# First version of a hand-synchronised kernel: selective scan, top-2 routing and expert feed-forward on five engines

A Trainium2 kernel in raw Bass, reviewed for correctness before it was run.

## The reference

~~~python
import numpy as np
import jax
import jax.numpy as jnp
def _softmax(x, axis=-1):
    return jax.nn.softmax(x, axis=axis)
def _gelu(x):
    return jax.nn.gelu(x, approximate=True)
def _silu(x):
    return jax.nn.silu(x)
def _sigmoid(x):
    return jax.nn.sigmoid(x)
def _layernorm(x, axis=-1, eps=1e-05):
    m = jnp.mean(x, axis=axis, keepdims=True)
    v = jnp.var(x, axis=axis, keepdims=True)
    return (x - m) / jnp.sqrt(v + eps)
def _scatter_add(tgt, idx, src, axis=0):
    return tgt.at[idx].add(src)
def _segment_sum(src, seg, n):
    return jax.ops.segment_sum(src, seg, n)
kernel_name = 'mk_seq_preln_d1_jaxref_r4_1f2186'
def setup_inputs(seed: int=0):
    np.random.seed(seed)
    _w = jnp.asarray
    def _L0_attn_setup():
        import jax, jax.numpy as jnp
        import numpy as np
        D_INNER, D_STATE, DT_RANK = (512, 16, 128)
        BATCH, SEQ = (2, 512)
        def _selective_scan(u, delta, A, B, C, D):
            dA = jnp.exp(delta[..., None] * A[None, None])
            dBu = (delta * u)[..., None] * B[:, :, None, :]
            def step(h, inp):
                dA_t, dBu_t, C_t = inp
                h = dA_t * h + dBu_t
                y_t = jnp.einsum('bdn,bn->bd', h, C_t)
                return (h, y_t)
            h0 = jnp.zeros((u.shape[0], u.shape[2], A.shape[1]), dtype=u.dtype)
            xs = (jnp.moveaxis(dA, 1, 0), jnp.moveaxis(dBu, 1, 0), jnp.moveaxis(C, 1, 0))
            _, ys = jax.lax.scan(step, h0, xs)
            y = jnp.moveaxis(ys, 0, 1)
            return y + u * D[None, None, :]
        key = jax.random.key(seed)
        ks = jax.random.split(key, 6)
        x = jax.random.normal(ks[0], (BATCH, SEQ, D_INNER), dtype=jnp.float32)
        A_log = jax.random.uniform(ks[1], (D_INNER, D_STATE), minval=-4.0, maxval=-1.0, dtype=jnp.float32)
        D = jnp.ones((D_INNER,), dtype=jnp.float32)
        x_proj_w = jax.random.normal(ks[2], (DT_RANK + 2 * D_STATE, D_INNER), dtype=jnp.float32) / np.sqrt(D_INNER)
        dt_proj_w = jax.random.normal(ks[3], (D_INNER, DT_RANK), dtype=jnp.float32) / np.sqrt(DT_RANK)
        dt_std = DT_RANK ** (-0.5)
        dt_proj_b = jax.random.uniform(ks[4], (D_INNER,), minval=-dt_std, maxval=dt_std, dtype=jnp.float32)
        return {'x': x, 'A_log': A_log, 'D': D, 'x_proj_w': x_proj_w, 'dt_proj_w': dt_proj_w, 'dt_proj_b': dt_proj_b}
    _L0_attn_in = _L0_attn_setup()
    def _L0_ffn_setup():
        import jax, jax.numpy as jnp
        import numpy as np
        TOP_K = 2
        key = jax.random.key(seed)
        ks = jax.random.split(key, 4)
        G, S, F, E, H = (4, 512, 512, 8, 512)
        return {'x': jax.random.normal(ks[0], (G, S, F), dtype=jnp.float32), 'router_logits': jax.random.normal(ks[1], (F, E), dtype=jnp.float32) * 0.02, 'gating_einsum': jax.random.normal(ks[2], (E, 2, H, F), dtype=jnp.float32) * 0.02, 'linear': jax.random.normal(ks[3], (E, H, F), dtype=jnp.float32) * 0.02, 'per_expert_scale': jnp.ones((E,), dtype=jnp.float32), 'router_scale': jnp.ones((F,), dtype=jnp.float32)}
    _L0_ffn_in = _L0_ffn_setup()
    _d = {'L0_attn_x': _L0_attn_in['x'], 'L0_attn_A_log': _L0_attn_in['A_log'], 'L0_attn_D': _L0_attn_in['D'], 'L0_attn_x_proj_w': _L0_attn_in['x_proj_w'], 'L0_attn_dt_proj_w': _L0_attn_in['dt_proj_w'], 'L0_attn_dt_proj_b': _L0_attn_in['dt_proj_b'], 'L0_ffn_router_logits': _L0_ffn_in['router_logits'], 'L0_ffn_gating_einsum': _L0_ffn_in['gating_einsum'], 'L0_ffn_linear': _L0_ffn_in['linear'], 'L0_ffn_per_expert_scale': _L0_ffn_in['per_expert_scale'], 'L0_ffn_router_scale': _L0_ffn_in['router_scale']}
    _x0 = _d['L0_attn_x']
    _d['L0_attn_x'] = jax.random.normal(jax.random.fold_in(jax.random.key(seed), 1), (1, 4096, 512), dtype=_x0.dtype)
    del _x0
    return _d
def reference(L0_attn_x, L0_attn_A_log, L0_attn_D, L0_attn_x_proj_w, L0_attn_dt_proj_w, L0_attn_dt_proj_b, L0_ffn_router_logits, L0_ffn_gating_einsum, L0_ffn_linear, L0_ffn_per_expert_scale, L0_ffn_router_scale):
    def _L0_attn_ref(x, A_log, D, x_proj_w, dt_proj_w, dt_proj_b):
        import jax, jax.numpy as jnp
        import numpy as np
        D_INNER, D_STATE, DT_RANK = (512, 16, 128)
        BATCH, SEQ = (2, 512)
        def _selective_scan(u, delta, A, B, C, D):
            dA = jnp.exp(delta[..., None] * A[None, None])
            dBu = (delta * u)[..., None] * B[:, :, None, :]
            def step(h, inp):
                dA_t, dBu_t, C_t = inp
                h = dA_t * h + dBu_t
                y_t = jnp.einsum('bdn,bn->bd', h, C_t)
                return (h, y_t)
            h0 = jnp.zeros((u.shape[0], u.shape[2], A.shape[1]), dtype=u.dtype)
            xs = (jnp.moveaxis(dA, 1, 0), jnp.moveaxis(dBu, 1, 0), jnp.moveaxis(C, 1, 0))
            _, ys = jax.lax.scan(step, h0, xs)
            y = jnp.moveaxis(ys, 0, 1)
            return y + u * D[None, None, :]
        x_dbl = jnp.einsum('bld,ed->ble', x, x_proj_w)
        delta_r = x_dbl[..., :DT_RANK]
        B = x_dbl[..., DT_RANK:DT_RANK + D_STATE]
        C = x_dbl[..., DT_RANK + D_STATE:]
        delta = jnp.einsum('blr,dr->bld', delta_r, dt_proj_w) + dt_proj_b
        delta = jax.nn.softplus(delta)
        A = -jnp.exp(A_log)
        return _selective_scan(x, delta, A, B, C, D)
    def _L0_ffn_ref(x, router_logits, gating_einsum, linear, per_expert_scale, router_scale):
        import jax, jax.numpy as jnp
        import numpy as np
        TOP_K = 2
        G, S, F = x.shape
        E = router_logits.shape[-1]
        H = linear.shape[1]
        k = TOP_K
        dtype = x.dtype
        var = jnp.mean(jnp.square(x.astype(jnp.float32)), axis=-1, keepdims=True)
        router_input = x * jax.lax.rsqrt(var + 1e-06).astype(dtype)
        root_size = jax.lax.rsqrt(jnp.array(F, dtype=dtype))
        router_input = router_input * root_size * router_scale.astype(dtype)
        logits = jnp.einsum('gsd,de->gse', router_input, router_logits.astype(dtype))
        logits32 = logits.astype(jnp.float32)
        probs = jax.nn.softmax(logits32, axis=-1)
        _, choices = jax.lax.approx_max_k(logits32, k=k)
        indicator = jax.nn.one_hot(choices, E, dtype=probs.dtype).sum(axis=-2)
        renorm = jnp.sum(indicator * probs, axis=-1, keepdims=True)
        renorm = jnp.where(renorm > 0.0, renorm, 1.0)
        weights = probs / renorm
        x_flat = x.reshape((-1, F))
        batch_size = G * S
        choices_flat = choices.ravel()
        xs_order = choices_flat.argsort()
        xs_reverse_argsort = xs_order.argsort()
        xs_indices = jnp.repeat(jnp.arange(batch_size), k)[xs_order]
        sorted_xs = x_flat[xs_indices, :]
        choices_oh = jax.nn.one_hot(choices, num_classes=E, dtype=jnp.int32)
        tokens_per_expert = jnp.sum(choices_oh, axis=(0, 1, 2))
        combine_weights = (choices_oh.astype(jnp.float32) * jnp.expand_dims(weights, axis=2)).sum(axis=-1).astype(weights.dtype)
        w_gate = jnp.transpose(gating_einsum, (0, 3, 1, 2)).reshape(E, F, 2 * H)
        gate_out = jax.lax.ragged_dot(sorted_xs, w_gate.astype(dtype), group_sizes=tokens_per_expert)
        gate_out = gate_out.reshape(gate_out.shape[0], 2, H)
        activation = jax.nn.gelu(gate_out[:, 0, :]) * gate_out[:, 1, :]
        expert_outputs = jax.lax.ragged_dot(activation, linear.astype(dtype), group_sizes=tokens_per_expert)
        expert_indices = jnp.repeat(jnp.arange(E), tokens_per_expert, total_repeat_length=expert_outputs.shape[0])
        expert_outputs = expert_outputs * per_expert_scale.astype(expert_outputs.dtype)[expert_indices, None]
        out = expert_outputs[xs_reverse_argsort].reshape((G, S, k, -1))
        out = jnp.einsum('blkd,blk->bld', out, combine_weights, preferred_element_type=out.dtype)
        return out
    x = L0_attn_x
    x = x + _L0_attn_ref(_layernorm(x, axis=-1), L0_attn_A_log, L0_attn_D, L0_attn_x_proj_w, L0_attn_dt_proj_w, L0_attn_dt_proj_b)
    x = x + _L0_ffn_ref(_layernorm(x, axis=-1), L0_ffn_router_logits, L0_ffn_gating_einsum, L0_ffn_linear, L0_ffn_per_expert_scale, L0_ffn_router_scale)
    return x
_drawn_inputs = setup_inputs
def setup_inputs(seed=0):
    import zlib
    import numpy as np
    out = dict(_drawn_inputs(seed))
    spreads = {'L0_attn_D': (1.0, 0.6),
     'L0_ffn_per_expert_scale': (1.0, 0.6),
     'L0_ffn_router_scale': (1.0, 0.6)}
    factors = {'L0_attn_dt_proj_b': 2.838,
     'L0_ffn_router_logits': 8.0,
     'L0_ffn_gating_einsum': 8.0,
     'L0_ffn_linear': 8.0}
    for name, (base, spread) in spreads.items():
        noise = np.random.default_rng([zlib.crc32(name.encode()), seed]).standard_normal(out[name].shape)
        drawn = base * np.exp(spread * noise) if base else spread * noise
        out[name] = jnp.asarray(drawn.astype(out[name].dtype))
    for name, factor in factors.items():
        out[name] = (out[name] * factor).astype(out[name].dtype)
    return out
~~~

## The kernel

A first version; none has passed the check yet.

The kernel runs a layer-normed selective scan over 4096 tokens in eight chunks of 512. It picks the top two of eight experts per token and scatters rows into per-expert regions in DRAM. It then streams 128-row tiles through the expert weights and accumulates the weighted results onto the residual already stored in `out`. All five engines run their own loops and are ordered only by counted semaphores, with weights, row tiles and result tiles prefetched or double-buffered.

~~~python
from contextlib import ExitStack
import concourse.bass as bass
from concourse import mybir
ALU = mybir.AluOpType
ACT = mybir.ActivationFunctionType
F32 = mybir.dt.float32
F32R = mybir.dt.float32r
I32 = mybir.dt.int32
U32 = mybir.dt.uint32
AX_X = mybir.AxisListType.X
P = 128
LN_EPS = 1e-5
RMS_EPS = 1e-6
def selective_scan_moe_kernel(nc, x, A_log, D, x_proj_T, dt_proj_T, dt_bias, router_logits,
                              expert_weights, expert_scale, router_scale, out):
    T, DM = x.shape
    NS = A_log.shape[1]
    R = dt_proj_T.shape[0]
    E = router_logits.shape[1]
    TOP_K = 2
    H = DM
    KB = DM // P
    CH = 512
    NC = T // CH
    TB = CH // P
    GB = 2
    NG = KB // GB
    UNITS = KB * NS
    UG = UNITS // NG
    REGION = T + P
    TAG = DM
    WCOL = DM + 1
    ROW = DM + 1 + E
    UN = 4
    TILES = -(-((TOP_K * T - E) // P + E) // UN) * UN
    TT = TILES + UN
    WROW = 2 * H + DM
    HR, PR, BR = 8, 4, 3
    ctx = ExitStack()
    with ctx:
        def sb(name, shape, dt=F32):
            return ctx.enter_context(nc.sbuf_tensor(name, shape, dt))
        def ps(name):
            return ctx.enter_context(nc.psum_tensor(name, [P, 512], F32))
        def sem(name):
            return ctx.enter_context(nc.semaphore(name))
        sorted_rows = nc.dram_tensor("sorted_rows", [E * REGION + P, ROW], F32).ap()
        ident = sb("ident", [P, P])
        before = sb("before", [P, P])
        ones = sb("ones", [P, P])
        pick = sb("pick", [64, 2 * NS, P], F32R)
        wx = sb("wx", [P, KB, R])
        wbc = sb("wbc", [P, KB, 64])
        wdt = sb("wdt", [P, DM])
        bdt = sb("bdt", [P, KB])
        a_neg = sb("a_neg", [P, KB, NS])
        d_skip = sb("d_skip", [P, KB])
        rscale = sb("rscale", [P, KB])
        wr = sb("wr", [P, KB, E])
        escale = sb("escale", [P, E])
        iota_e = sb("iota_e", [P, E])
        region_of = sb("region_of", [P, E])
        pad_rows = sb("pad_rows", [P, ROW])
        pid = sb("pid", [P, 1])
        x_in = sb("x_in", [P, TB, DM])
        xn = sb("xn", [P, TB, DM])
        u = sb("u", [P, KB, CH])
        dr = sb("dr", [P, CH])
        bc = sb("bc", [64, CH], F32R)
        delta = sb("delta", [P, KB, CH])
        du = sb("du", [P, KB, CH])
        zabs = sb("zabs", [P, CH])
        soft = sb("soft", [P, 2, CH])
        brep = sb("brep", [P, 2, CH])
        dbu = sb("dbu", [P, BR, CH])
        h = sb("h", [P, HR, CH])
        pick_f = h[0:64].rearrange("p r (m q) -> p (r m) q", q=P)
        prod = sb("prod", [P, PR, CH])
        state = sb("state", [P, UNITS])
        yd = sb("yd", [P, KB, CH])
        x1 = sb("x1", [P, TB, DM])
        rows = sb("rows", [P, TB, ROW])
        x2T = yd[:].rearrange("p b (k t) -> p b k t", t=P)
        sq = sb("sq", [P, DM])
        st6 = sb("st6", [P, TB, 6])
        mv = sb("mv", [P, TB, 2])
        rstd = sb("rstd", [P, TB])
        nmr = sb("nmr", [P, TB])
        var_eps = sb("var_eps", [P, TB])
        neg_half = sb("neg_half", [P, TB])
        msq = sb("msq", [P, TB])
        rrms = sb("rrms", [P, TB])
        lg = sb("lg", [P, TB, E])
        mx = sb("mx", [P, TB, E])
        ix = sb("ix", [P, TB, E], U32)
        ixf = sb("ixf", [P, TB, TOP_K])
        ex = sb("ex", [P, TB, E])
        s1 = sb("s1", [P, TB])
        oh = sb("oh", [P, TOP_K, TB, E])
        chosen = sb("chosen", [P, TB, E])
        seen = sb("seen", [P, TB + 1, E])
        place = sb("place", [P, TB, E])
        slotf = sb("slotf", [P, TOP_K, TB])
        slot = sb("slot", [P, TOP_K, TB], I32)
        tagf = sb("tagf", [P, TB])
        cnt = sb("cnt", [P, E])
        padf = sb("padf", [P, E])
        pad_slot = sb("pad_slot", [P, E], I32)
        t_i = sb("t_i", [P, E], I32)
        nt = sb("nt", [P, E])
        incl = sb("incl", [P, E])
        excl = sb("excl", [P, E])
        zero_e = sb("zero_e", [P, E])
        jrow = sb("jrow", [1, TT])
        w3 = sb("w3", [1, TT, E])
        v3 = sb("v3", [1, TT, E])
        base_e = sb("base_e", [1, E])
        need_e = sb("need_e", [1, E])
        jt = sb("jt", [1, TT])
        t_row = sb("t_row", [1, TT], I32)
        t_exp = sb("t_exp", [1, TT], I32)
        t_load = sb("t_load", [1, TT], I32)
        t_need = sb("t_need", [1, TT], I32)
        e_f = sb("e_f", [1, TT])
        wexp = sb("wexp", [P, 2, KB, WROW])
        xt = sb("xt", [P, UN, ROW])
        xT = xn[:, 0].rearrange("p (k t) -> p k t", t=P)
        aT = xn[:, 1].rearrange("p (k t) -> p k t", t=P)
        act, g_act = xn[:, 2], xn[:, 3]
        cw = sb("cw", [P, UN])
        tag = sb("tag", [P, UN], I32)
        ysb = sb("ysb", [P, 2, DM])
        bank = [ps(f"bank{i}") for i in range(8)]
        y_ps, da_ps, c_ps, b_ps, work = bank[0:2], bank[2:4], bank[4:6], bank[6], bank[7]
        xT_ps, gate_ps, up_ps, aT_ps, o_ps = bank[0], bank[1], bank[2], bank[3], bank[4]
        S = {n: sem(n) for n in (
            "waited_alone pads_placed var_ready var_eps_ready rstd_ready mean_sq_ready rms_ready consts consts_copied weights_in a_exp a_ready wr_ready x_in_done stats_ready xn_ready work_full work_free "
            "bc_hi softplus_ready du_ready z_ready exp_z_ready "
            "b_full b_copied c_full da_ready dbu_ready scan_done prod_ready prod_used state_saved y_taken "
            "x1_stored x2_ready sum_sq sums_ready ex_in ex_ready rows_ready slots_ready rows_out chosen_ready "
            "own_v own_p pads_in counts tables pad_ready pads_out w_in tile_in xT_full xT_ready gu_full "
            "gelu_ready act_ready aT_full aT_ready o_full y_ready tag_ready added cw_ready").split()}
        block = ctx.enter_context(nc.Block())
        def alone(eng):
            eng.sem_inc(S["waited_alone"], 1)
        class Own:
            def __init__(self, eng, name, base=0):
                self.eng, self.sem, self.base, self.k = eng, S[name], base, 0
            def link(self, ins):
                self.k += 1
                ins.then_inc(self.sem, 1)
                self.eng.wait_ge(self.sem, self.base + self.k)
        W_U, W_R, W_BC, W_Z = 0, KB, KB + 1, KB + 2
        W_X1 = W_Z + KB
        W_X2 = W_X1 + TB
        W_LG = W_X2 + TB
        W_RANK = W_LG + 1
        W_ALL = W_RANK + 1
        @block.sync
        def _(sp):
            n = 0
            for dst, src in (
                (wx[:], x_proj_T[:, 0:R].rearrange("(k p) e -> p k e", p=P)),
                (wbc[:, :, 0:32], x_proj_T[:, R:R + 2 * NS].rearrange("(k p) e -> p k e", p=P)),
                (wbc[:, :, 32:64], x_proj_T[:, R:R + 2 * NS].rearrange("(k p) e -> p k e", p=P)),
                (wdt[:], dt_proj_T),
                (bdt[:], dt_bias),
                (a_neg[:], A_log.rearrange("(k p) n -> p k n", p=P)),
                (d_skip[:], D),
                (rscale[:], router_scale),
                (wr[:], router_logits.rearrange("(k p) e -> p k e", p=P)),
                (escale[:], expert_scale.partition_broadcast(P)),
            ):
                sp.dma_start(dst, src).then_inc(S["weights_in"], 16)
                n += 1
            assert n == 10
            sp.wait_ge(S["consts"], 1)
            sp.dma_start(sorted_rows[E * REGION:E * REGION + P, :], pad_rows[:]).then_inc(S["pads_out"], 16)
            sp.dma_start(out[T:T + P, :], pad_rows[:, 0:DM]).then_inc(S["pads_out"], 16)
            with sp.Fori(0, NC) as c:
                sp.wait_ge(S["work_free"], c * W_ALL)
                sp.dma_start(x_in[:], x[bass.ds(c * CH, CH), :].rearrange("(b p) d -> p b d", p=P))\
                  .then_inc(S["x_in_done"], 16)
                sp.wait_ge(S["work_free"], c * W_ALL + W_X2)
                sp.dma_start(out[bass.ds(c * CH, CH), :].rearrange("(b p) d -> p b d", p=P), x1[:])\
                  .then_inc(S["x1_stored"], 16)
            sp.dma_start(wexp[:, 0], expert_weights[0]).then_inc(S["w_in"], 16)
            sp.wait_ge(S["tables"], 1)
            sp.wait_ge(S["rows_out"], NC * TB * TOP_K * 16)
            sp.wait_ge(S["pads_out"], 32)
            sp.wait_ge(S["pads_placed"], 16 * E)
            def load_tile(j, slot_):
                row = sp.value_load(t_row[0:1, bass.ds(j, 1)], min_val=0, max_val=E * REGION)
                sp.dma_start(xt[:, slot_], sorted_rows[bass.ds(row, P), :]).then_inc(S["tile_in"], 16)
            def load_weights(j):
                sp.wait_ge(S["w_in"], j * 16 + 16)
                fresh = sp.value_load(t_load[0:1, bass.ds(j, 1)], min_val=0, max_val=E - 1)
                sp.dma_start(wexp[:, bass.ds(fresh % 2, 1)].rearrange("p a k w -> p (a k w)"),
                             expert_weights[bass.ds(fresh, 1)].rearrange("a p k w -> (a p) (k w)"),
                             cond=fresh > 0).then_inc(S["w_in"], 16)
            for q in range(UN):
                load_tile(q, q)
            with sp.Fori(0, TILES // UN) as turn:
                for q in range(UN):
                    j = turn * UN + q
                    sp.wait_ge(S["o_full"], j)
                    load_weights(j)
                    sp.wait_ge(S["xT_full"], j + 1)
                    sp.wait_ge(S["tag_ready"], j + 1)
                    load_tile(j + UN, q)
            sp.wait_ge(S["w_in"], (TILES + 1) * 16)
            sp.wait_ge(S["tile_in"], TT * 16)
        @block.gpsimd
        def _(gp):
            own = Own(gp, "own_p")
            gp.memset(ident[:], 0.0)
            gp.memset(before[:], 1.0)
            gp.memset(pick_f, 0.0)
            gp.memset(pad_rows[:], 0.0)
            gp.memset(zero_e[:], 0.0)
            gp.memset(neg_half[:], -0.5)
            gp.memset(state[:], 0.0)
            gp.memset(seen[:, TB, :], 0.0)
            own.link(gp.memset(ones[:], 1.0))
            gp.affine_select(out=ident[:], in_=ident[:], compare_op=ALU.not_equal, fill=1.0, base=0,
                             pattern=[[-1, P]], channel_multiplier=1)
            gp.affine_select(out=before[:], in_=before[:], compare_op=ALU.is_gt, fill=0.0, base=0,
                             pattern=[[1, P]], channel_multiplier=-1)
            own.link(gp.affine_select(out=pick_f, in_=pick_f, compare_op=ALU.not_equal, fill=1.0, base=0,
                                      pattern=[[-1, 2 * NS], [0, P]], channel_multiplier=1))
            gp.affine_select(out=pick_f, in_=pick_f, compare_op=ALU.not_equal, fill=1.0, base=-32,
                             pattern=[[-1, 2 * NS], [0, P]], channel_multiplier=1)
            gp.iota(iota_e[:], pattern=[[1, E]], base=0, channel_multiplier=0, allow_small_or_imprecise_dtypes=True)
            gp.iota(region_of[:], pattern=[[REGION, E]], base=0, channel_multiplier=0, allow_small_or_imprecise_dtypes=True)
            gp.iota(pid[:], pattern=[[0, 1]], base=0, channel_multiplier=1, allow_small_or_imprecise_dtypes=True)
            gp.iota(tagf[:], pattern=[[P, TB]], base=0, channel_multiplier=1, allow_small_or_imprecise_dtypes=True)
            gp.iota(jrow[:], pattern=[[1, TT]], base=0, channel_multiplier=0, allow_small_or_imprecise_dtypes=True)
            gp.iota(pad_rows[:, TAG:TAG + 1].bitcast(I32), pattern=[[0, 1]], base=T, channel_multiplier=1)\
              .then_inc(S["consts"], 1)
            def inverse_root(count):
                gp.wait_ge(S["var_ready"], count)
                alone(gp)
                gp.tensor_scalar(var_eps[:], mv[:, :, 1], LN_EPS, None, ALU.add).then_inc(S["var_eps_ready"], 1)
                gp.wait_ge(S["var_eps_ready"], count)
                gp.tensor_tensor(rstd[:], var_eps[:], neg_half[:], ALU.pow).then_inc(S["rstd_ready"], 1)
            with gp.Fori(0, NC) as c:
                inverse_root(c * 2 + 1)
                for i in range(UNITS):
                    g, n, dd = i // UG, i % UG // GB, i % GB
                    b = g * GB + dd
                    if dd == 0:
                        gp.wait_ge(S["b_copied"], c * NG * NS + (g * NS + n + 1))
                    if n == 0:
                        gp.wait_ge(S["du_ready"], c * KB + (b + 1))
                    if i >= BR:
                        gp.wait_ge(S["scan_done"], c * UNITS + (i - BR + 1))
                    gp.tensor_tensor(dbu[:, i % BR], du[:, b], brep[:, n % 2], ALU.mult).then_inc(S["dbu_ready"], 1)
                gp.wait_ge(S["xn_ready"], c * TB + TB)
                inverse_root(c * 2 + 2)
                gp.wait_ge(S["sum_sq"], c * TB + TB)
                alone(gp)
                gp.tensor_scalar(rrms[:], msq[:], 1.0 / DM, RMS_EPS, ALU.mult, ALU.add).then_inc(S["mean_sq_ready"], 1)
                gp.wait_ge(S["mean_sq_ready"], c + 1)
                gp.tensor_tensor(rrms[:], rrms[:], neg_half[:], ALU.pow).then_inc(S["rms_ready"], 1)
                gp.wait_ge(S["slots_ready"], c + 1)
                gp.wait_ge(S["rows_ready"], c + 1)
                alone(gp)
                for b in range(TB):
                    for k in range(TOP_K):
                        gp.indirect_dma_start(out=sorted_rows, out_offset=bass.IndirectOffsetOnAxis(ap=slot[:, k, b:b + 1], axis=0),
                                              in_=rows[:, b, :], in_offset=None).then_inc(S["rows_out"], 16)
            gp.wait_ge(S["pad_ready"], 1)
            for e in range(E):
                gp.indirect_dma_start(out=sorted_rows, out_offset=bass.IndirectOffsetOnAxis(ap=pad_slot[:, e:e + 1], axis=0),
                                      in_=pad_rows[:], in_offset=None).then_inc(S["pads_placed"], 16)
            gp.wait_ge(S["x1_stored"], 16 * NC)
            gp.wait_ge(S["pads_out"], 32)
            with gp.Fori(0, TILES // UN) as turn:
                for q in range(UN):
                    j = turn * UN + q
                    gp.wait_ge(S["tag_ready"], j + 1)
                    gp.wait_ge(S["y_ready"], j + 1)
                    gp.wait_ge(S["added"], j * 16)
                    alone(gp)
                    gp.indirect_dma_start(out=out, out_offset=bass.IndirectOffsetOnAxis(ap=tag[:, q:q + 1], axis=0),
                                          in_=ysb[:, q % 2], in_offset=None, compute_op=ALU.add).then_inc(S["added"], 16)
            gp.wait_ge(S["added"], 16 * TILES)
        @block.scalar
        def _(ac):
            ac.wait_ge(S["weights_in"], 160)
            nc.scalar.activation(a_neg[:], a_neg[:], ACT.Exp).then_inc(S["a_exp"], 1)
            ac.wait_ge(S["a_ready"], 1)
            def take(c, k):
                ac.wait_ge(S["work_full"], c * W_ALL + (k + 1))
            with ac.Fori(0, NC) as c:
                ac.wait_ge(S["stats_ready"], c * 2 + 1)
                for b in range(TB):
                    nc.scalar.activation(xn[:, b], x_in[:, b], ACT.Identity, bias=nmr[:, b:b + 1],
                                         scale=rstd[:, b:b + 1]).then_inc(S["xn_ready"], 1)
                for b in range(KB):
                    take(c, W_U + b)
                    nc.scalar.copy(u[:, b], work[:]).then_inc(S["work_free"], 1)
                take(c, W_R)
                nc.scalar.copy(dr[:], work[:]).then_inc(S["work_free"], 1)
                take(c, W_BC)
                nc.scalar.copy(bc[:], work[0:64, :]).then_inc(S["bc_hi"], 1)
                for b in range(KB):
                    take(c, W_Z + b)
                    ac.wait_ge(S["softplus_ready"], c * KB + b)
                    nc.scalar.activation(zabs[:], work[:], ACT.Abs, bias=bdt[:, b:b + 1]).then_inc(S["z_ready"], 1)
                    nc.scalar.activation(delta[:, b], work[:], ACT.Relu, bias=bdt[:, b:b + 1]).then_inc(S["work_free"], 1)
                    ac.wait_ge(S["z_ready"], c * KB + (b + 1))
                    nc.scalar.activation(zabs[:], zabs[:], ACT.Exp, scale=-1.0).then_inc(S["exp_z_ready"], 1)
                    ac.wait_ge(S["exp_z_ready"], c * KB + (b + 1))
                    if b >= 2:
                        ac.wait_ge(S["du_ready"], c * KB + (b - 1))
                    nc.scalar.activation(soft[:, b % 2], zabs[:], ACT.Ln, bias=1.0).then_inc(S["softplus_ready"], 1)
                for i in range(UNITS + 3):
                    if i < UNITS:
                        g, n, dd = i // UG, i % UG // GB, i % GB
                        b = g * GB + dd
                        if dd == 0:
                            m = g * NS + n
                            ac.wait_ge(S["b_full"], c * NG * NS + (m + 1))
                            if i >= 2 * GB:
                                ac.wait_ge(S["dbu_ready"], c * UNITS + (i - GB))
                            nc.scalar.copy(brep[:, n % 2], b_ps[:]).then_inc(S["b_copied"], 1)
                        if i < KB:
                            ac.wait_ge(S["du_ready"], c * KB + KB)
                        if i >= 2:
                            ac.wait_ge(S["scan_done"], c * UNITS + (i - 1))
                        nc.scalar.activation(da_ps[i % 2][:], delta[:, b], ACT.Exp,
                                             scale=a_neg[:, b, n:n + 1]).then_inc(S["da_ready"], 1)
                    if i >= 6 and (i - 6) % 4 == 0:
                        q = (i - 6) // 4
                        ac.wait_ge(S["scan_done"], c * UNITS + (4 * q + 4))
                        nc.scalar.copy(state[:, 4 * q:4 * q + 4], h[:, 4 * q % HR:4 * q % HR + 4, CH - 1]).then_inc(S["state_saved"], 1)
                ac.wait_ge(S["stats_ready"], c * 2 + 2)
                ac.wait_ge(S["rows_out"], c * (TB * TOP_K * 16))
                for b in range(TB):
                    nc.scalar.activation(rows[:, b, 0:DM], x1[:, b], ACT.Identity, bias=nmr[:, b:b + 1],
                                         scale=rstd[:, b:b + 1]).then_inc(S["x2_ready"], 1)
                for b in range(TB):
                    ac.wait_ge(S["x2_ready"], c * TB + (b + 1))
                    ac.wait_ge(S["sum_sq"], c * TB + b)
                    nc.scalar.activation(sq[:], rows[:, b, 0:DM], ACT.Square,
                                         accum_out=msq[:, b:b + 1]).then_inc(S["sum_sq"], 1)
                for b in range(TB):
                    take(c, W_X2 + b)
                    nc.scalar.copy(x2T[:, b].rearrange("p k t -> p (k t)"), work[:]).then_inc(S["work_free"], 1)
                ac.wait_ge(S["ex_in"], c + 1)
                nc.scalar.activation(ex[:], ex[:], ACT.Exp).then_inc(S["ex_ready"], 1)
            def copy_xT(j):
                ac.wait_ge(S["xT_full"], j + 1)
                nc.scalar.copy(xT.rearrange("p k t -> p (k t)"), xT_ps[:]).then_inc(S["xT_ready"], 1)
            def gelu(j):
                ac.wait_ge(S["gu_full"], j + 1)
                nc.scalar.activation(g_act, gate_ps[:], ACT.Gelu_apprx_tanh).then_inc(S["gelu_ready"], 1)
            def copy_aT(j):
                ac.wait_ge(S["aT_full"], j + 1)
                nc.scalar.copy(aT.rearrange("p k t -> p (k t)"), aT_ps[:]).then_inc(S["aT_ready"], 1)
            def tile(j, prev):
                copy_aT(prev)
                gelu(j)
            copy_xT(0)
            gelu(0)
            copy_xT(1)
            with ac.Fori(0, (TILES - UN) // UN) as turn:
                for q in range(UN):
                    tile(turn * UN + (q + 1), turn * UN + q)
                    copy_xT(turn * UN + (q + 2))
            for j in range(TILES - UN + 1, TILES):
                tile(j, j - 1)
                if j + 1 < TILES:
                    copy_xT(j + 1)
            copy_aT(TILES - 1)
        @block.vector
        def _(dv):
            own = Own(dv, "own_v")
            dv.wait_ge(S["consts"], 1)
            own.link(nc.vector.tensor_copy(pick[:], pick_f))
            dv.wait_ge(S["a_exp"], 1)
            nc.vector.tensor_scalar(a_neg[:], a_neg[:], -1.0, None, ALU.mult).then_inc(S["a_ready"], 1)
            for k in range(KB):
                nc.vector.tensor_scalar(wr[:, k], wr[:, k], rscale[:, k:k + 1], float(DM) ** -0.5, ALU.mult,
                                        ALU.mult).then_inc(S["wr_ready"], 1)
            setup = own.k
            def norm(own, count, src, src_sem, src_count):
                for b in range(TB):
                    if src_sem is not None:
                        dv.wait_ge(src_sem, src_count + b)
                    own.link(nc.vector.bn_stats(st6[:, b], src[:, b]))
                    alone(dv)
                    last = nc.vector.bn_aggr(mv[:, b], st6[:, b])
                last.then_inc(S["var_ready"], 1)
                dv.wait_ge(S["rstd_ready"], count)
                nc.vector.scalar_tensor_tensor(nmr[:], mv[:, :, 0], -1.0, rstd[:], ALU.mult, ALU.mult)\
                  .then_inc(S["stats_ready"], 1)
            PER = 34
            with dv.Fori(0, NC) as c:
                own = Own(dv, "own_v", c * PER + setup)
                def take(k):
                    dv.wait_ge(S["work_full"], c * W_ALL + (k + 1))
                dv.wait_ge(S["x_in_done"], c * 16 + 16)
                norm(own, c * 2 + 1, x_in, None, 0)
                dv.wait_ge(S["bc_hi"], c + 1)
                nc.vector.tensor_tensor(bc[32:64, :], work[32:64, :], bc[32:64, :].bitcast(F32), ALU.subtract)\
                  .then_inc(S["work_free"], 1)
                for b in range(KB):
                    dv.wait_ge(S["softplus_ready"], c * KB + (b + 1))
                    own.link(nc.vector.tensor_tensor(delta[:, b], delta[:, b], soft[:, b % 2], ALU.add))
                    nc.vector.tensor_tensor(du[:, b], delta[:, b], u[:, b], ALU.mult).then_inc(S["du_ready"], 1)
                def scan(i):
                    g, n, dd = i // UG, i % UG // GB, i % GB
                    dv.wait_ge(S["da_ready"], c * UNITS + (i + 1))
                    dv.wait_ge(S["dbu_ready"], c * UNITS + (i + 1))
                    if i >= HR and i % 4 == 0:
                        dv.wait_ge(S["state_saved"], c * (UNITS // 4) + (i // 4 - 1))
                    elif i == 0:
                        dv.wait_ge(S["state_saved"], c * (UNITS // 4))
                    nc.vector.tensor_tensor_scan(h[:, i % HR], da_ps[i % 2][:], dbu[:, i % BR], state[:, i:i + 1],
                                                 ALU.mult, ALU.add).then_inc(S["scan_done"], 1)
                scan(0)
                for i in range(UNITS):
                    g, n, dd = i // UG, i % UG // GB, i % GB
                    if i + 1 < UNITS:
                        scan(i + 1)
                    if dd == 0:
                        dv.wait_ge(S["c_full"], c * NG * NS + (g * NS + n + 1))
                    dv.wait_ge(S["scan_done"], c * UNITS + (i + 1))
                    if i >= PR:
                        dv.wait_ge(S["prod_used"], c * UNITS + (i - PR + 1))
                    nc.vector.tensor_tensor(prod[:, i % PR], h[:, i % HR], c_ps[n % 2][:], ALU.mult)\
                      .then_inc(S["prod_ready"], 1)
                    if i % UG == UG - 1:
                        dv.wait_ge(S["prod_used"], c * UNITS + (i + 1))
                        for q in range(GB):
                            b = g * GB + q
                            nc.vector.scalar_tensor_tensor(yd[:, b], u[:, b], d_skip[:, b:b + 1], y_ps[q][:],
                                                           ALU.mult, ALU.add).then_inc(S["y_taken"], 1)
                for b in range(TB):
                    take(W_X1 + b)
                    if b == 0:
                        dv.wait_ge(S["x1_stored"], c * 16)
                    nc.vector.tensor_tensor(x1[:, b], work[:], x_in[:, b], ALU.add).then_inc(S["work_free"], 1)
                dv.wait_ge(S["xn_ready"], c * TB + TB)
                norm(own, c * 2 + 2, x1, S["work_free"], c * W_ALL + (W_X1 + 1))
                dv.wait_ge(S["rms_ready"], c + 1)
                take(W_LG)
                nc.vector.tensor_tensor(lg[:], work[:, 0:TB * E].rearrange("p (b e) -> p b e", e=E),
                                        rrms[:].unsqueeze(2).broadcast_to([P, TB, E]), ALU.mult).then_inc(S["work_free"], 1)
                dv.wait_ge(S["work_free"], c * W_ALL + (W_LG + 1))
                alone(dv)
                for b in range(TB):
                    last = nc.vector.max(mx[:, b], lg[:, b])
                own.link(last)
                alone(dv)
                for b in range(TB):
                    last = nc.vector.max_index(ix[:, b], mx[:, b], lg[:, b])
                own.link(last)
                nc.vector.tensor_tensor(ex[:], lg[:], mx[:, :, 0:1].broadcast_to([P, TB, E]), ALU.subtract)\
                  .then_inc(S["ex_in"], 1)
                own.link(nc.vector.tensor_copy(ixf[:], ix[:, :, 0:TOP_K]))
                for k in range(TOP_K):
                    last = nc.vector.tensor_tensor(oh[:, k], iota_e[:].unsqueeze(1).broadcast_to([P, TB, E]),
                                                   ixf[:, :, k:k + 1].broadcast_to([P, TB, E]), ALU.is_equal)
                own.link(last)
                own.link(nc.vector.tensor_tensor(chosen[:], oh[:, 0], oh[:, 1], ALU.add))
                own.link(nc.vector.tensor_copy(seen[:, 0], seen[:, TB]))
                for b in range(TB):
                    last = nc.vector.tensor_tensor(seen[:, b + 1], seen[:, b], chosen[:, b], ALU.add)
                    if b < TB - 1:
                        own.link(last)
                last.then_inc(S["chosen_ready"], 1)
                dv.wait_ge(S["ex_ready"], c + 1)
                own.link(nc.vector.tensor_reduce(s1[:], ex[:], axis=AX_X, op=ALU.add))
                own.link(nc.vector.reciprocal(s1[:], s1[:]))
                own.link(nc.vector.tensor_tensor(ex[:], ex[:], s1[:].unsqueeze(2).broadcast_to([P, TB, E]), ALU.mult))
                own.link(nc.vector.tensor_tensor(ex[:], ex[:], chosen[:], ALU.mult))
                own.link(nc.vector.tensor_reduce(s1[:], ex[:], axis=AX_X, op=ALU.add))
                own.link(nc.vector.reciprocal(s1[:], s1[:]))
                own.link(nc.vector.tensor_tensor(ex[:], ex[:], s1[:].unsqueeze(2).broadcast_to([P, TB, E]), ALU.mult))
                dv.wait_ge(S["rows_out"], c * (TB * TOP_K * 16))
                own.link(nc.vector.tensor_tensor(rows[:, :, WCOL:WCOL + E], ex[:],
                                                 escale[:].unsqueeze(1).broadcast_to([P, TB, E]), ALU.mult))
                own.link(nc.vector.tensor_copy(rows[:, :, TAG:TAG + 1].bitcast(I32), tagf[:].unsqueeze(2)))
                nc.vector.tensor_scalar(tagf[:], tagf[:], float(CH), None, ALU.add).then_inc(S["rows_ready"], 1)
                take(W_RANK)
                nc.vector.tensor_tensor(place[:], work[:, 0:TB * E].rearrange("p (b e) -> p b e", e=E),
                                        region_of[:].unsqueeze(1).broadcast_to([P, TB, E]), ALU.add).then_inc(S["work_free"], 1)
                dv.wait_ge(S["work_free"], c * W_ALL + W_ALL)
                for k in range(TOP_K):
                    own.link(nc.vector.tensor_tensor(oh[:, k], oh[:, k], place[:], ALU.mult))
                    own.link(nc.vector.tensor_reduce(slotf[:, k], oh[:, k], axis=AX_X, op=ALU.add))
                nc.vector.tensor_copy(slot[:], slotf[:]).then_inc(S["slots_ready"], 1)
                assert own.k == PER, own.k
            own = Own(dv, "own_v", NC * PER + setup)
            dv.wait_ge(S["counts"], 1)
            own.link(nc.vector.tensor_copy(cnt[:], work[:, 0:E]))
            own.link(nc.vector.tensor_tensor(padf[:], cnt[:], region_of[:], ALU.add))
            own.link(nc.vector.tensor_scalar(padf[:], padf[:], pid[:], None, ALU.add))
            nc.vector.tensor_copy(pad_slot[:], padf[:]).then_inc(S["pad_ready"], 1)
            own.link(nc.vector.tensor_scalar(nt[:], cnt[:], float(P - 1), None, ALU.add))
            own.link(nc.vector.tensor_copy(t_i[:], nt[:]))
            own.link(nc.vector.tensor_scalar(t_i[:], t_i[:], P.bit_length() - 1, None, ALU.arith_shift_right))
            own.link(nc.vector.tensor_copy(nt[:], t_i[:]))
            own.link(nc.vector.tensor_scalar(nt[:], nt[:], 1.0, None, ALU.max))
            own.link(nc.vector.tensor_tensor_scan(incl[:], nt[:], zero_e[:], 0.0, ALU.add, ALU.add))
            own.link(nc.vector.tensor_tensor(excl[:], incl[:], nt[:], ALU.subtract))
            own.link(nc.vector.scalar_tensor_tensor(base_e[:], excl[0:1, :], float(-P), region_of[0:1, :], ALU.mult, ALU.add))
            own.link(nc.vector.memset(need_e[:], 16.0))
            own.link(nc.vector.tensor_scalar(need_e[:, 1:E], excl[0:1, 0:E - 1], 2.0, 16.0, ALU.add, ALU.mult))
            J = jrow[:].unsqueeze(2).broadcast_to([1, TT, E])
            def per_tile(v):
                return v.unsqueeze(1).broadcast_to([1, TT, E])
            own.link(nc.vector.tensor_tensor(w3[:], J, per_tile(incl[0:1, :]), ALU.is_ge))
            own.link(nc.vector.tensor_reduce(e_f[:], w3[:], axis=AX_X, op=ALU.add))
            own.link(nc.vector.tensor_scalar(jt[:], e_f[:], float(E - 1), None, ALU.min))
            own.link(nc.vector.tensor_copy(t_exp[:], jt[:]))
            own.link(nc.vector.tensor_tensor(w3[:], iota_e[0:1, :].unsqueeze(1).broadcast_to([1, TT, E]),
                                             e_f[:].unsqueeze(2).broadcast_to([1, TT, E]), ALU.is_equal))
            own.link(nc.vector.tensor_tensor(v3[:], w3[:], per_tile(need_e[:]), ALU.mult))
            own.link(nc.vector.tensor_reduce(jt[:], v3[:], axis=AX_X, op=ALU.add))
            own.link(nc.vector.tensor_scalar(jt[:], jt[:], 16.0, None, ALU.max))
            own.link(nc.vector.tensor_copy(t_need[:], jt[:]))
            own.link(nc.vector.tensor_scalar(v3[:], J, float(P), None, ALU.mult))
            own.link(nc.vector.tensor_tensor(v3[:], v3[:], per_tile(base_e[:]), ALU.add))
            own.link(nc.vector.tensor_tensor(v3[:], v3[:], w3[:], ALU.mult))
            own.link(nc.vector.tensor_reduce(jt[:], v3[:], axis=AX_X, op=ALU.add))
            own.link(nc.vector.tensor_scalar(e_f[:], e_f[:], float(E), float(E * REGION), ALU.is_equal, ALU.mult))
            own.link(nc.vector.tensor_tensor(jt[:], jt[:], e_f[:], ALU.add))
            own.link(nc.vector.tensor_copy(t_row[:], jt[:]))
            own.link(nc.vector.tensor_tensor(w3[:], J, per_tile(excl[0:1, :]), ALU.is_equal))
            own.link(nc.vector.tensor_scalar(v3[:], iota_e[0:1, :].unsqueeze(1).broadcast_to([1, TT, E]), 1.0, None, ALU.add))
            own.link(nc.vector.tensor_tensor(w3[:], w3[:], v3[:], ALU.mult))
            own.link(nc.vector.tensor_reduce(jt[:], w3[:], axis=AX_X, op=ALU.add))
            own.link(nc.vector.tensor_scalar(e_f[:], jt[:], float(E), None, ALU.is_lt))
            own.link(nc.vector.tensor_tensor(jt[:], jt[:], e_f[:], ALU.mult))
            nc.vector.tensor_copy(t_load[:], jt[:]).then_inc(S["tables"], 1)
            def tags(j, q):
                e_j = dv.value_load(t_exp[0:1, bass.ds(j, 1)], min_val=0, max_val=E - 1)
                dv.wait_ge(S["tile_in"], j * 16 + 16)
                nc.vector.tensor_copy(cw[:, q:q + 1], xt[:, q, bass.ds(e_j + WCOL, 1)]).then_inc(S["cw_ready"], 1)
                nc.vector.tensor_copy(tag[:, q:q + 1], xt[:, q, TAG:TAG + 1].bitcast(I32)).then_inc(S["tag_ready"], 1)
            def gate(j):
                dv.wait_ge(S["gelu_ready"], j + 1)
                nc.vector.tensor_tensor(act, g_act, up_ps[:], ALU.mult).then_inc(S["act_ready"], 1)
            def weigh(j, q):
                dv.wait_ge(S["o_full"], j + 1)
                dv.wait_ge(S["cw_ready"], j + 1)
                if isinstance(j, int) and j < 2:
                    pass
                else:
                    dv.wait_ge(S["added"], j * 16 - 16)
                nc.vector.tensor_scalar(ysb[:, q % 2], o_ps[:], cw[:, q:q + 1], None, ALU.mult).then_inc(S["y_ready"], 1)
            tags(0, 0)
            gate(0)
            tags(1, 1)
            gate(1)
            weigh(0, 0)
            with dv.Fori(0, (TILES - UN) // UN) as turn:
                for q in range(UN):
                    j = turn * UN + (q + 2)
                    tags(j, (q + 2) % UN)
                    gate(j)
                    weigh(turn * UN + (q + 1), (q + 1) % UN)
            for j in range(TILES - UN + 2, TILES):
                tags(j, j % UN)
                gate(j)
                weigh(j - 1, (j - 1) % UN)
            weigh(TILES - 1, (TILES - 1) % UN)
        @block.tensor
        def _(pe):
            pe.wait_ge(S["consts"], 1)
            pe.wait_ge(S["own_v"], 1)
            pe.wait_ge(S["weights_in"], 160)
            pe.wait_ge(S["wr_ready"], KB)
            with pe.Fori(0, NC) as c:
                def use(k):
                    pe.wait_ge(S["work_free"], c * W_ALL + k)
                pe.wait_ge(S["xn_ready"], c * TB + TB)
                for b in range(KB):
                    use(W_U + b)
                    for t in range(TB):
                        last = nc.tensor.transpose(work[:, t * P:(t + 1) * P], xn[:, t, b * P:(b + 1) * P], ident[:])
                    last.then_inc(S["work_full"], 1)
                use(W_R)
                for k in range(KB):
                    last = nc.tensor.matmul(work[:], wx[:, k, :], u[:, k, :], start=k == 0, stop=k == KB - 1)
                last.then_inc(S["work_full"], 1)
                use(W_BC)
                for k in range(KB):
                    last = nc.tensor.matmul(work[0:64, :], wbc[:, k, :], u[:, k, :], start=k == 0, stop=k == KB - 1)
                last.then_inc(S["work_full"], 1)
                for b in range(KB):
                    use(W_Z + b)
                    nc.tensor.matmul(work[:], wdt[:, b * P:(b + 1) * P], dr[:], start=True, stop=True)\
                      .then_inc(S["work_full"], 1)
                def spread(g, n):
                    m = g * NS + n
                    pe.wait_ge(S["b_copied"], c * NG * NS + m)
                    nc.tensor.matmul(b_ps[:], pick[:, n], bc[:], start=True, stop=True).then_inc(S["b_full"], 1)
                    if m >= 2:
                        pe.wait_ge(S["prod_ready"], c * UNITS + (m - 1) * GB)
                    nc.tensor.matmul(c_ps[n % 2][:], pick[:, NS + n], bc[:], start=True, stop=True).then_inc(S["c_full"], 1)
                spread(0, 0)
                for i in range(UNITS):
                    g, n, dd = i // UG, i % UG // GB, i % GB
                    if dd == 0 and i + GB < UNITS:
                        spread((i + GB) // UG, (i + GB) % UG // GB)
                    if n == 0:
                        pe.wait_ge(S["y_taken"], c * KB + g * GB)
                    pe.wait_ge(S["prod_ready"], c * UNITS + (i + 1))
                    nc.tensor.matmul(y_ps[dd][:], ident[:], prod[:, i % PR], start=n == 0, stop=n == NS - 1)\
                        .then_inc(S["prod_used"], 1)
                pe.wait_ge(S["y_taken"], c * KB + KB)
                for t in range(TB):
                    use(W_X1 + t)
                    for k in range(KB):
                        last = nc.tensor.transpose(work[:, k * P:(k + 1) * P], yd[:, k, t * P:(t + 1) * P], ident[:])
                    last.then_inc(S["work_full"], 1)
                for t in range(TB):
                    pe.wait_ge(S["x2_ready"], c * TB + (t + 1))
                    use(W_X2 + t)
                    for k in range(KB):
                        last = nc.tensor.transpose(work[:, k * P:(k + 1) * P], rows[:, t, k * P:(k + 1) * P], ident[:])
                    last.then_inc(S["work_full"], 1)
                use(W_LG)
                for t in range(TB):
                    for k in range(KB):
                        last = nc.tensor.matmul(work[:, t * E:(t + 1) * E], x2T[:, t, k, :], wr[:, k, :],
                                                start=k == 0, stop=k == KB - 1)
                last.then_inc(S["work_full"], 1)
                use(W_RANK)
                pe.wait_ge(S["chosen_ready"], c + 1)
                nc.tensor.matmul(work[:, 0:TB * E], before[:], chosen[:].rearrange("p b e -> p (b e)"), start=True, stop=False)
                nc.tensor.matmul(work[:, 0:TB * E], ones[:], seen[:, 0:TB].rearrange("p b e -> p (b e)"), start=False,
                                 stop=True).then_inc(S["work_full"], 1)
            pe.wait_ge(S["work_free"], NC * W_ALL)
            nc.tensor.matmul(work[:, 0:E], ones[:], seen[:, TB], start=True, stop=True).then_inc(S["counts"], 1)
            def transpose_rows(j, q):
                pe.wait_ge(S["tile_in"], j * 16 + 16)
                for k in range(KB):
                    last = nc.tensor.transpose(xT_ps[:, k * P:(k + 1) * P], xt[:, q, k * P:(k + 1) * P], ident[:])
                last.then_inc(S["xT_full"], 1)
            def transpose_act(j):
                pe.wait_ge(S["act_ready"], j + 1)
                for k in range(KB):
                    last = nc.tensor.transpose(aT_ps[:, k * P:(k + 1) * P], act[:, k * P:(k + 1) * P], ident[:])
                last.then_inc(S["aT_full"], 1)
            def weights_of(j):
                e_j = pe.value_load(t_exp[0:1, bass.ds(j, 1)], min_val=0, max_val=E - 1)
                return wexp[:, bass.ds(e_j % 2, 1)].rearrange("p a k w -> p (a k) w")
            def gate_up(j):
                w = weights_of(j)
                need = pe.value_load(t_need[0:1, bass.ds(j, 1)], min_val=16, max_val=16 * (TT + 1))
                pe.wait_ge(S["w_in"], need)
                pe.wait_ge(S["xT_ready"], j + 1)
                for half, dst in ((0, gate_ps), (1, up_ps)):
                    for k in range(KB):
                        last = nc.tensor.matmul(dst[:], xT[:, k, :], w[:, k, half * H:(half + 1) * H],
                                                start=k == 0, stop=k == KB - 1)
                last.then_inc(S["gu_full"], 1)
            def down(j):
                w = weights_of(j)
                pe.wait_ge(S["aT_ready"], j + 1)
                pe.wait_ge(S["y_ready"], j)
                for k in range(KB):
                    last = nc.tensor.matmul(o_ps[:], aT[:, k, :], w[:, k, 2 * H:2 * H + DM], start=k == 0, stop=k == KB - 1)
                last.then_inc(S["o_full"], 1)
            pe.wait_ge(S["tables"], 1)
            transpose_rows(0, 0)
            gate_up(0)
            transpose_rows(1, 1)
            with pe.Fori(0, (TILES - UN) // UN) as turn:
                for q in range(UN):
                    prev = turn * UN + q
                    transpose_act(prev)
                    gate_up(turn * UN + (q + 1))
                    transpose_rows(turn * UN + (q + 2), (q + 2) % UN)
                    down(prev)
            for j in range(TILES - UN + 1, TILES):
                transpose_act(j - 1)
                gate_up(j)
                if j + 1 < TILES:
                    transpose_rows(j + 1, (j + 1) % UN)
                down(j - 1)
            transpose_act(TILES - 1)
            down(TILES - 1)
def kernel(L0_attn_x, L0_attn_A_log, L0_attn_D, L0_attn_x_proj_w, L0_attn_dt_proj_w, L0_attn_dt_proj_b,
           L0_ffn_router_logits, L0_ffn_gating_einsum, L0_ffn_linear, L0_ffn_per_expert_scale, L0_ffn_router_scale):
    import numpy as np
    import concourse.bacc as bacc
    from concourse.bass_utils import run_bass_kernel_spmd
    def columns(v):
        return np.asarray(v).reshape(-1, P).T
    x = np.asarray(L0_attn_x)
    B, T, DM = x.shape
    gating = np.asarray(L0_ffn_gating_einsum)
    down = np.asarray(L0_ffn_linear)
    E, _, H, F = gating.shape
    gate_up = gating.transpose(0, 3, 1, 2).reshape(E, F // P, P, 2 * H)
    weights = np.concatenate([gate_up, down.reshape(E, H // P, P, F)], axis=3).transpose(0, 2, 1, 3)
    arrays = {
        "x": x.reshape(B * T, DM),
        "A_log": L0_attn_A_log,
        "D": columns(L0_attn_D),
        "x_proj_T": np.asarray(L0_attn_x_proj_w).T,
        "dt_proj_T": np.asarray(L0_attn_dt_proj_w).T,
        "dt_bias": columns(L0_attn_dt_proj_b),
        "router_logits": L0_ffn_router_logits,
        "expert_weights": weights,
        "expert_scale": L0_ffn_per_expert_scale,
        "router_scale": columns(L0_ffn_router_scale),
    }
    arrays = {n: np.ascontiguousarray(a) for n, a in arrays.items()}
    nc = bacc.Bacc("TRN2", target_bir_lowering=False, num_devices=1)
    args = [nc.dram_tensor(n, a.shape, mybir.dt.from_np(a.dtype), kind="ExternalInput").ap() for n, a in arrays.items()]
    out = nc.dram_tensor("out", (B * T + P, DM), F32, kind="ExternalOutput").ap()
    selective_scan_moe_kernel(nc, *args, out)
    r = run_bass_kernel_spmd(nc, [arrays], core_ids=[0])
    return r.results[0]["out"][:B * T].reshape(B, T, DM)
~~~

## The check

The check is the build for the chip, then a run in the instruction-level simulator with its race detector on. The run must end, and the outputs must be finite and agree with the reference within bounds. The ways it can end:

A. it passes
B. a data race: two accesses to the same memory (SBUF, PSUM or DRAM) that nothing orders, a PSUM bank conflict among them
C. a semaphore race: a wait that different increments can meet, or an increment or clear that is not ordered with a wait and can change what the wait sees
D. deadlock or hang: instructions wait on each other for ever, whether the build finds the cycle, the simulator stops, or the run times out
E. NaN or inf turns up in an output or on the way
F. wrong values: finite, but they differ from the reference by more than the check allows
G. a read of memory that was never written or still holds another tile's data, or an access out of bounds
H. the build refuses the kernel: no space, an operand or instruction that the hardware rules do not allow, or a check of the builder such as low-precision accumulation
I. the chip stops the program with an error

## The review, before the run

Sizes: NC=8, TB=KB=4, UNITS=64, W_ALL=20, TILES=72, TT=76, E=8, REGION=4224.

**Space.** The SBUF tensors sum to about 209,200 bytes per partition, under the roughly 208 KiB available. PSUM is exactly eight banks. There are 64 semaphores.

**`work` bank.** Frees per chunk are U 4, R 1, BC 1 (DVE), Z 4, X1 4, X2 4, LG 1 and RANK 1, which is 20. ACT and DVE both increment `work_free`, but each increment follows a PE fill that waited for the previous one, so the order is fixed. For BC, DVE reads only after `bc_hi`.

**Scan.**
- `da_ps` waits `scan_done` i-1, `dbu` waits i-2, `prod` waits `prod_used` i-3, and `brep` waits `dbu_ready` i-2. All match their ring depths.
- `h` reuse waits `state_saved` i//4-1, and there are 16 saves per chunk.
- `c_ps` waits (m-1)*GB.
- `spread` runs one n ahead, and following the waits through i=30..34 shows no cycle.

**Same-engine reads after writes.** The links in the DVE loop count 4+4+4+22=34, equal to `PER`. ACT's `zabs`, `sq` and `rows` chains each wait on themselves.

**Routing.**
- `before` is strictly j>p, and `seen` gives counts from earlier blocks.
- Pads cover cnt..cnt+127 inside REGION, so every tile row is written.
- Tiles number at most 71. Surplus tiles read the pad block at E*REGION.
- Pad tags T+p are distinct within a tile, so the accumulate scatter never repeats an index.

**Aliases.** `pick_f` in `h`, `x2T` in `yd`, and `xT`/`aT`/`act`/`g_act` in `xn` each have their old reader finished through a semaphore chain.

**Expert weights.** Expert e+1 loads at tile excl[e] after `o_full` ≥ j, and `need_e` is (excl[e]+2)*16, which matches. `sp.wait_ge(S["w_in"], j * 16 + 16)` keeps one load in flight, so the count names one DMA. This relies on a skipped `cond` DMA still incrementing.

**Other DMA counts.** `weights_in`, `pads_out`, `pads_placed` and `rows_out` are waited at the total issued. `x_in_done` and `x1_stored` have one transfer in flight. `added` is serialised by `gp.wait_ge(S["added"], j * 16)`.

**`tile_in`, the least trusted place.** `for q in range(UN): load_tile(q, q)` issues four DMAs at once, each doing `.then_inc(S["tile_in"], 16)` on one semaphore. PE (`transpose_rows`) and DVE (`tags`) then wait `S["tile_in"], j * 16 + 16`, which for j=0 is 16 while 64 increments are outstanding.

In steady state SP issues tile j+4 after `xT_full` and `tag_ready` reach j+1. Tile j is then consumed, but j+1, j+2 and j+3 may all still be moving. Nothing orders their increments.

The Trainium skill's "DMA: Bandwidth & Descriptors" page says a DMA is spread over up to 16 engines that finish independently. It says completion is not FIFO per issuing engine, and that two in-flight DMAs sharing a semaphore can satisfy a wait before the earlier one has landed. It asks for one semaphore per in-flight slot.

Here the 16 can be made up of, say, 12 increments from tile 0 and 4 from tile 1. PE would then transpose `xt[:, 0]` with part of it not yet written. The `xT_full` and `tag_ready` guards protect slot reuse only; they do not say which load met the count. This is the only DMA semaphore in the kernel waited below its issued total with several transfers open. A detector that treats DMAs from one queue as unordered reports it; one that assumes FIFO would let the version through.

**Numerics.** Softplus as relu + ln(1+exp(-|z|)) is stable. B and C are split into high and low float32r halves, which recovers precision. Routing is fp32. LG groups in one bank run one after another, so `start` does no harm.

**Build.** `pow` on GpSimd, the shift with an immediate, and dynamic slices look intended but cannot be confirmed here. Eight scatters in flight per chunk touch disjoint rows; a detector that takes the whole tensor as the destination would object.

Chances: A 29, B 9, C 45, D 4, E 1, F 4, G 2, H 5, I 1.

Forecast: C.

## The result

The version failed with a semaphore race.

~~~text
SemaphoreRace: DVE (I-4661) waits for semaphore $151 tile_in >= 16, which can be met by SP (I-104) (incremented it to 16) and also by SP (I-132) (incremented it to 48): on hardware the wait may pass after either.
~~~

## The repair

A later version passed the same check. Against the failing version:

~~~diff
--- before.py
+++ after.py
@@ -138,8 +138,9 @@
             "bc_hi softplus_ready du_ready z_ready exp_z_ready "
             "b_full b_copied c_full da_ready dbu_ready scan_done prod_ready prod_used state_saved y_taken "
             "x1_stored x2_ready sum_sq sums_ready ex_in ex_ready rows_ready slots_ready rows_out chosen_ready "
-            "own_v own_p pads_in counts tables pad_ready pads_out w_in tile_in xT_full xT_ready gu_full "
+            "own_v own_p counts tables pad_ready pads_out w_in xT_full xT_ready gu_full "
             "gelu_ready act_ready aT_full aT_ready o_full y_ready tag_ready added cw_ready").split()}
+        tile_in = [sem(f"tile_in{q}") for q in range(UN)]
         block = ctx.enter_context(nc.Block())
         def alone(eng):
             eng.sem_inc(S["waited_alone"], 1)
@@ -191,7 +192,7 @@
             sp.wait_ge(S["pads_placed"], 16 * E)
             def load_tile(j, slot_):
                 row = sp.value_load(t_row[0:1, bass.ds(j, 1)], min_val=0, max_val=E * REGION)
-                sp.dma_start(xt[:, slot_], sorted_rows[bass.ds(row, P), :]).then_inc(S["tile_in"], 16)
+                sp.dma_start(xt[:, slot_], sorted_rows[bass.ds(row, P), :]).then_inc(tile_in[slot_], 16)
             def load_weights(j):
                 sp.wait_ge(S["w_in"], j * 16 + 16)
                 fresh = sp.value_load(t_load[0:1, bass.ds(j, 1)], min_val=0, max_val=E - 1)
@@ -209,7 +210,8 @@
                     sp.wait_ge(S["tag_ready"], j + 1)
                     load_tile(j + UN, q)
             sp.wait_ge(S["w_in"], (TILES + 1) * 16)
-            sp.wait_ge(S["tile_in"], TT * 16)
+            for q in range(UN):
+                sp.wait_ge(tile_in[q], TT // UN * 16)
         @block.gpsimd
         def _(gp):
             own = Own(gp, "own_p")
@@ -537,9 +539,9 @@
             own.link(nc.vector.tensor_scalar(e_f[:], jt[:], float(E), None, ALU.is_lt))
             own.link(nc.vector.tensor_tensor(jt[:], jt[:], e_f[:], ALU.mult))
             nc.vector.tensor_copy(t_load[:], jt[:]).then_inc(S["tables"], 1)
-            def tags(j, q):
+            def tags(j, q, loads):
                 e_j = dv.value_load(t_exp[0:1, bass.ds(j, 1)], min_val=0, max_val=E - 1)
-                dv.wait_ge(S["tile_in"], j * 16 + 16)
+                dv.wait_ge(tile_in[q], loads * 16)
                 nc.vector.tensor_copy(cw[:, q:q + 1], xt[:, q, bass.ds(e_j + WCOL, 1)]).then_inc(S["cw_ready"], 1)
                 nc.vector.tensor_copy(tag[:, q:q + 1], xt[:, q, TAG:TAG + 1].bitcast(I32)).then_inc(S["tag_ready"], 1)
             def gate(j):
@@ -553,19 +555,19 @@
                 else:
                     dv.wait_ge(S["added"], j * 16 - 16)
                 nc.vector.tensor_scalar(ysb[:, q % 2], o_ps[:], cw[:, q:q + 1], None, ALU.mult).then_inc(S["y_ready"], 1)
-            tags(0, 0)
+            tags(0, 0, 1)
             gate(0)
-            tags(1, 1)
+            tags(1, 1, 1)
             gate(1)
             weigh(0, 0)
             with dv.Fori(0, (TILES - UN) // UN) as turn:
                 for q in range(UN):
                     j = turn * UN + (q + 2)
-                    tags(j, (q + 2) % UN)
+                    tags(j, (q + 2) % UN, turn + ((q + 2) // UN + 1))
                     gate(j)
                     weigh(turn * UN + (q + 1), (q + 1) % UN)
             for j in range(TILES - UN + 2, TILES):
-                tags(j, j % UN)
+                tags(j, j % UN, j // UN + 1)
                 gate(j)
                 weigh(j - 1, (j - 1) % UN)
             weigh(TILES - 1, (TILES - 1) % UN)
@@ -638,8 +640,8 @@
                                  stop=True).then_inc(S["work_full"], 1)
             pe.wait_ge(S["work_free"], NC * W_ALL)
             nc.tensor.matmul(work[:, 0:E], ones[:], seen[:, TB], start=True, stop=True).then_inc(S["counts"], 1)
-            def transpose_rows(j, q):
-                pe.wait_ge(S["tile_in"], j * 16 + 16)
+            def transpose_rows(j, q, loads):
+                pe.wait_ge(tile_in[q], loads * 16)
                 for k in range(KB):
                     last = nc.tensor.transpose(xT_ps[:, k * P:(k + 1) * P], xt[:, q, k * P:(k + 1) * P], ident[:])
                 last.then_inc(S["xT_full"], 1)
@@ -669,21 +671,21 @@
                     last = nc.tensor.matmul(o_ps[:], aT[:, k, :], w[:, k, 2 * H:2 * H + DM], start=k == 0, stop=k == KB - 1)
                 last.then_inc(S["o_full"], 1)
             pe.wait_ge(S["tables"], 1)
-            transpose_rows(0, 0)
+            transpose_rows(0, 0, 1)
             gate_up(0)
-            transpose_rows(1, 1)
+            transpose_rows(1, 1, 1)
             with pe.Fori(0, (TILES - UN) // UN) as turn:
                 for q in range(UN):
                     prev = turn * UN + q
                     transpose_act(prev)
                     gate_up(turn * UN + (q + 1))
-                    transpose_rows(turn * UN + (q + 2), (q + 2) % UN)
+                    transpose_rows(turn * UN + (q + 2), (q + 2) % UN, turn + ((q + 2) // UN + 1))
                     down(prev)
             for j in range(TILES - UN + 1, TILES):
                 transpose_act(j - 1)
                 gate_up(j)
                 if j + 1 < TILES:
-                    transpose_rows(j + 1, (j + 1) % UN)
+                    transpose_rows(j + 1, (j + 1) % UN, (j + 1) // UN + 1)
                 down(j - 1)
             transpose_act(TILES - 1)
             down(TILES - 1)
~~~

## Why

**The fault.** Every row-tile load signals one semaphore: `sp.dma_start(xt[:, slot_], sorted_rows[bass.ds(row, P), :]).then_inc(S["tile_in"], 16)`. The prologue `for q in range(UN): load_tile(q, q)` issues four of them with UN = 4, and no wait on `tile_in` between them. The four loads together raise the count to 64.

On DVE, `tags` waits `dv.wait_ge(S["tile_in"], j * 16 + 16)`. The value 16 arises only for j = 0, so the reported wait is the one in `tags(0, 0)`. In the simulated run one SP instruction brought the count to 16 and another brought it to 48, that is, 3 × 16.

No wait orders the increments of the four loads. Increments from any of the open loads can count toward the 16, so the wait does not say that `xt[:, 0]` has landed. That is the tool's complaint: the wait "can be met by SP (I-104) (incremented it to 16) and also by SP (I-132) (incremented it to 48)".

PE has the same defect in `transpose_rows`, with `pe.wait_ge(S["tile_in"], j * 16 + 16)`. The tool reported only the DVE wait.

The loop does not close the gap. SP issues tile j+4 after `xT_full` and `tag_ready` reach j+1. That proves tile j was consumed, but j+1, j+2 and j+3 may still be moving on the same semaphore. The guards protect reuse of a slot; they do not identify which load filled the count.

**What the repair does.** `tile_in = [sem(f"tile_in{q}") for q in range(UN)]` gives each slot its own semaphore, and the load increments `tile_in[slot_]`. Both consumers wait `tile_in[q]` for `loads * 16`, where `loads` is how many times that slot has been filled.

- For j = turn·4 + q + 2 the loop passes `turn + ((q + 2) // UN + 1)`, which equals j // 4 + 1.
- The tails pass the same expression in plain integers.
- SP's final wait becomes `TT // UN * 16`. With TT = 76 that is 19 loads per slot: one from the prologue and 18 from the loop.

At most one load is open per semaphore. The next load into slot q is issued only after `xT_full` and `tag_ready` show that PE and DVE have passed their waits for the previous one. The full increment can therefore come only from the intended load.

This is a cure and not a silencing of the check: the wait now names the data it guards, and four loads may still be in flight. It is the arrangement the Trainium skill's "DMA: Bandwidth & Descriptors" page asks for, one semaphore per in-flight slot.

The removal of `pads_in` has nothing to do with the fault. No line of the kernel waits on that name or increments it. Every other changed line carries the new semaphores or the new count.

**What is not settled.** The message does not say which tile I-132 loads, only that it brought the count to 48 in that run. No comparison of values is shown. Holding back each load until the previous one has landed should also remove the ambiguity, at the price of having only one load in flight (not run).

## On a chip

It could do harm on a chip too: the Trainium skill's "DMA: Bandwidth & Descriptors" page says a DMA's engines finish independently, and reports partitions still stale on trn2 when two DMAs in flight shared a semaphore. By the kernel's code, DVE could then take wrong tags or combine weights from `xt`, and PE could transpose rows that had not yet arrived. No chip run of this kernel is shown.

## The review in hindsight

The review was right in letter and place. The deciding step was counting open transfers against the waited value: "for j=0 is 16 while 64 increments are outstanding". It then checked whether the steady-state guards helped and found that they "protect slot reuse only; they do not say which load met the count". The tool named the same wait value and the same semaphore.

Comparing all the DMA semaphores was also sound. The others are waited at the total issued so far or have a single transfer open, and the repair touches none of them except to delete the unused `pads_in`.

The review left 29 for a pass and noted that a detector that assumes FIFO would let the version through. The result shows that this detector does not assume it for these loads. No real flaw in the reasoning stands out.

## What to carry to other kernels

For every DMA semaphore, count how many transfers can be open when a wait on it runs. If a wait asks for less than the total issued while several are open, and nothing orders the increments it counts before the rest, the count does not say which transfer landed. In a prefetch ring, give each slot its own semaphore and wait for the number of fills of that slot times 16. Check also that the slot's next load is issued only after every consumer has passed its wait for the last one and finished reading it; a guard on slot reuse alone does not order the arrivals.
